# A change to a kernel

A Trainium2 kernel in raw Bass. Each change is traced through the code before it is run; then its result is given, and at the end why.

## The inputs

From the reference program:

~~~python
kernel_name = 'mk_lm_tower_d1_tok_ids512_r4_0ba816'
~~~

The reference program's inputs, by name, type and shape:

~~~text
x: int32 [8, 1024]
L0_tok_w: float32 [50257, 128]
L0_attn_Wq: float32 [128, 128]
L0_attn_Wk: float32 [128, 128]
L0_attn_Wv: float32 [128, 128]
L0_attn_Wo: float32 [128, 128]
L0_ffn_gate_w: float32 [64, 128]
L0_ffn_w1: float32 [64, 128, 64]
L0_ffn_w3: float32 [64, 128, 64]
L0_ffn_w2: float32 [64, 64, 128]
L0_ffn_sw1: float32 [128, 128]
L0_ffn_sw3: float32 [128, 128]
L0_ffn_sw2: float32 [128, 128]
~~~

## The kernel

This version passes the check below. Parts that the changes do not touch are left out, as marked.

~~~python
from contextlib import ExitStack
import concourse.bass as bass
from concourse import mybir
F32, BF16, I32, U32 = mybir.dt.float32, mybir.dt.bfloat16, mybir.dt.int32, mybir.dt.uint32
ALU = mybir.AluOpType
ACT = mybir.ActivationFunctionType
AX = mybir.AxisListType
P = 128
HEADS, HD = 8, 16
PAIRS = HEADS // 2
W = 64
EPS = 1e-5
SCALE = HD ** -0.5
MASKED = 1e30
CAP, ROUTE_SCALE = 256, 2.5
DEPTH = 4
HEAD_ROUNDS, TAIL_ROUNDS = 3, 3
GATHER, NORM1, PROJ, SCORE, VALUE, ATTN, OUTP, NORM2, GATE, ROUTE, SCATTER = range(11)
def lm_tower(nc, x, tok_w, Wq, Wk, Wv, Wo, gate_w, w1, w3, w2, sw1, sw3, sw2, out):
    BATCH, SEQ = x.shape
    E, D, H = w1.shape
    TILES = BATCH * SEQ // P
    SEQ_TILES = SEQ // P
    LOOPS = TILES // DEPTH - HEAD_ROUNDS
    EPAIRS = E // 2
    GROUPS = TILES // DEPTH
    SLOTS = E * CAP
    ROW = D + 4
    VW = 2 * HD + 1
    ZCOLS = 8 * ROW
    NO_ROW = 2 * BATCH * SEQ
    assert D == P and SEQ_TILES % 8 == 0 and 2 * H == P and E == W
    out_rows = out.rearrange("b s d -> (b s) d")
    xslots = nc.dram_tensor("xslots", [SLOTS, ROW], F32, kind="Internal").ap()
    ytok = nc.dram_tensor("ytok", [2 * BATCH * SEQ, D], F32, kind="Internal").ap()
    ctx = ExitStack()
    with ctx:
        def sb(name, shape, dt=F32):
            return ctx.enter_context(nc.sbuf_tensor(name, shape, dt))
        def sem(name):
            return ctx.enter_context(nc.semaphore(name))
        ident = sb("ident", [P, P])
        identb = sb("identb", [P, P], BF16)
        before = sb("before", [P, P], BF16)
        base = sb("base", [P, E], BF16)
        count = sb("count", [P, E], BF16)
        onesb = sb("onesb", [P, P], BF16)
        masks = sb("masks", [P, 2, 4, W], BF16)
        qscale = sb("qscale", [P, 2])
        limit_at = sb("limit_at", [P, E, 2])
# ... lines 51 to 54 left out
        neghalf = sb("neghalf", [P, 2])
        epscol = sb("epscol", [P, 2])
        zeros = sb("zeros", [P, ZCOLS])
        raw = sb("raw", [P, 4, P])
        wo_perm = sb("wo_perm", [P, P])
# ... lines 60 to 80 left out
        KT = sb("KT", [P, 2, DEPTH, W])
        QT = sb("QT", [P, 2, 2, 2, W])
        V = sb("V", [P, DEPTH, 2, PAIRS * VW])
# ... lines 84 to 92 left out
        top = sb("top", [P, 8])
        topi = sb("topi", [P, 8], U32)
        limit = sb("limit", [P, 3])
        pick = sb("pick", [P, 2, 2, E], BF16)
        rank = sb("rank", [P, 2, E])
        seat, over = sb("seat", [P, 2]), sb("over", [P, 2])
        slot = sb("slot", [P, DEPTH, 2], I32)
        xs = sb("xs", [P, DEPTH, 4, ROW])
        other = sb("other", [P, DEPTH, 4])
        row_f = sb("row_f", [P, DEPTH, 4])
        row_i = sb("row_i", [P, DEPTH, 4], I32)
        w13 = sb("w13", [P, DEPTH, 2, 2, H])
        w2s = sb("w2s", [P, DEPTH, P])
        xsT = sb("xsT", [P, 2, 4 * P])
        silu = sb("silu", [P, 2, 4, H])
        hid = sb("hid", [P, 2, 2, 2, H])
        hidT = sb("hidT", [P, 2, 2 * P])
        ys = sb("ys", [P, DEPTH, 4 * P])
        silu_sh, hid_sh = sb("silu_sh", [P, 2 * P]), sb("hid_sh", [P, 2 * P])
        wait_holder = sb("wait_holder", [P, 1])
        ysel = sb("ysel", [P, DEPTH, DEPTH, 2 * P])
        ps = ctx.enter_context(nc.psum_tensor("ps", [P, 8, 512], F32))
        def S(pair):
            return ps[:, pair, 0:2 * P]
        def PT(half):
            return ps[:, 4 + half, :]
        p_v = ps[:, 4, 0:P]
        p_xT, p_turn, p_x2T = ps[:, 6, 0:P], ps[:, 6, P:3 * P], ps[:, 6, 3 * P:4 * P]
        p_q, p_k, p_log = ps[:, 6, 0:P], ps[:, 6, P:2 * P], ps[:, 6, 2 * P:2 * P + E]
        p_wo, p_rank = ps[:, 7, 0:P], ps[:, 7, P:P + E]
        p_o = ps[:, 7, 0:2 * PAIRS * VW]
        consts_ready = sem("consts_ready")
        pool_setup = sem("pool_setup")
        dve_setup = sem("dve_setup")
        weights_in = sem("weights_in")
        ids_in = sem("ids_in")
        shared_in = sem("shared_in")
        setup_T, ids_ready, ids_T, wo_ready, act_setup = (
            sem("setup_T"), sem("ids_ready"), sem("ids_T"), sem("wo_ready"), sem("act_setup"))
        zeroed, ytok_zeroed = sem("zeroed"), sem("ytok_zeroed")
        id_picked = sem("id_picked")
        gathered = [sem(f"gathered{r}") for r in range(DEPTH)]
# ... lines 135 to 167 left out
        N_IDENT, N_POOL_SETUP, N_DVE_SETUP, N_WEIGHTS, N_ZERO = 2, 16, 16, 5, SLOTS // (P * 8)
        def place(i, u, k):
            s = DEPTH * HEAD_ROUNDS + u - k
            return DEPTH * i + s, i + s // DEPTH, s % DEPTH
        def live(t):
            return not isinstance(t, int) or 0 <= t < TILES
        def past(t, lag):
            return not isinstance(t, int) or t >= lag
        def rounds(eng, step):
            for i in range(-HEAD_ROUNDS, 0):
                for u in range(DEPTH):
                    step(i, u)
            with eng.Fori(0, LOOPS) as i:
                for u in range(DEPTH):
                    step(i, u)
            for i in range(LOOPS, LOOPS + TAIL_ROUNDS):
                for u in range(DEPTH):
                    step(i, u)
        def tile_cols(t, n=P):
            return bass.ds(t * n, n)
        def pair_rounds(eng, step, depth):
            for u in range(DEPTH):
                step(0, u)
            with eng.Fori(1, EPAIRS // DEPTH) as i:
                for u in range(DEPTH):
                    step(i, u)
            for u in range(depth - 1):
                step(EPAIRS // DEPTH, u)
        def pair_place(i, u, k):
            return DEPTH * i + (u - k), i + (u - k) // DEPTH, (u - k) % DEPTH
        def pair_live(j):
            return not isinstance(j, int) or 0 <= j < EPAIRS
        block = ctx.enter_context(nc.Block())
        @block.sync
        def _(sp):
# ... lines 203 to 207 left out
            def load_weights(j, r):
                sp.dma_start(w13[:, r, :, 0, :], w1[bass.ds(j * 2, 2)].rearrange("e d h -> d e h")).then_inc(w_in[r], 16)
                sp.dma_start(w13[:, r, :, 1, :], w3[bass.ds(j * 2, 2)].rearrange("e d h -> d e h")).then_inc(w_in[r], 16)
                sp.dma_start(w2s[:, r, :], w2[bass.ds(j * 2, 2)].rearrange("e h d -> (e h) d")).then_inc(w_in[r], 16)
            def load_slots(j, r):
                sp.dma_start(xs[:, r, :, :].rearrange("p (e i) f -> p e (i f)", e=2),
                             xslots[bass.ds(j * (2 * CAP), 2 * CAP), :].rearrange("(e p i) f -> p e (i f)", e=2, i=2)
                             ).then_inc(xs_in[r], 16)
            def step(i, u):
                t, q, r = place(i, u, NORM1)
                if live(t):
                    sp.wait_ge(gathered[r], 16 * (q + 1))
                    sp.dma_start(hres[:, tile_cols(t)], hg[:, r, :]).then_inc(res_saved[r], 16)
                t, q, r = place(i, u, GATE)
                if live(t):
                    sp.wait_ge(mix_ready, t + 3)
                    sp.dma_start(x2T_all[:, tile_cols(t)], mixT[:, r % 2, 1, :]).then_inc(x2T_saved[r % 2], 16)
                n = DEPTH * (i + HEAD_ROUNDS) + u - 1
                if isinstance(i, int) and 0 <= n < N_ZERO // 2:
                    for h in (2 * n, 2 * n + 1):
                        sp.dma_start(xslots[h * 8 * P:(h + 1) * 8 * P, :].rearrange("(p a) d -> p (a d)", p=P),
                                     zeros[:, :]).then_inc(zeroed, 16)
                n = DEPTH * (i - LOOPS) + u
                if isinstance(i, int) and 0 <= n < 8:
                    for h in (2 * n, 2 * n + 1):
                        rows = NO_ROW // 16
                        sp.dma_start(ytok[h * rows:(h + 1) * rows, :].rearrange("(p a) d -> p (a d)", p=P),
                                     zeros[:, 0:rows * D // P]).then_inc(ytok_zeroed, 16)
                if isinstance(i, int) and n == 8:
                    sp.dma_start(shared13[:, 0, :], sw1).then_inc(shared_in, 16)
                    sp.dma_start(shared13[:, 1, :], sw3).then_inc(shared_in, 16)
                    sp.dma_start(shared2[:, :], sw2).then_inc(shared_in, 16)
                    for r in range(DEPTH):
                        load_weights(r, r)
            rounds(sp, step)
            for r in range(DEPTH):
                sp.wait_ge(scattered[r], 32 * (TILES // DEPTH))
            for r in range(DEPTH):
                load_slots(r, r)
            def refill(j, r):
                if not isinstance(j, int) or j + DEPTH < EPAIRS:
                    sp.wait_ge(xsT_done, j + 1)
                    sp.wait_ge(tags_read, j + 1)
                    load_slots(j + DEPTH, r)
                if not isinstance(j, int) or 2 <= j < EPAIRS - 2:
                    sp.wait_ge(y_done, j - 1)
                    load_weights(j + 2, (r + 2) % DEPTH)
            for r in range(DEPTH):
# ... lines 256 to 261 left out
            def load_y(g, r):
                sp.dma_start(ysel[:, r, :, :],
                             ytok[bass.ds(g * (2 * DEPTH * P), 2 * DEPTH * P), :].rearrange("(n p k) d -> p n (k d)", p=P, k=2)
                             ).then_inc(y_in[r], 16)
            def store(g):
                sp.wait_ge(complete, g + 1)
                sp.dma_start(out_rows[bass.ds(g * (DEPTH * P), DEPTH * P), :].rearrange("(n p) d -> p n d", p=P),
                             hres[:, tile_cols(g, DEPTH * P)].rearrange("p (n d) -> p n d", d=D)).then_inc(stored, 16)
            for r in range(DEPTH):
                sp.wait_ge(y_out[r], 64 * (EPAIRS // DEPTH))
            for r in range(DEPTH):
                load_y(r, r)
            with sp.Fori(0, GROUPS // DEPTH - 1) as i:
                for r in range(DEPTH):
                    store(DEPTH * i + r)
                    load_y(DEPTH * (i + 1) + r, r)
            for r in range(DEPTH):
                store(GROUPS - DEPTH + r)
            sp.wait_ge(stored, 16 * GROUPS)
            sp.wait_ge(zeroed, 16 * N_ZERO)
            sp.wait_ge(ytok_zeroed, 16 * 16)
        @block.gpsimd
        def _(pool):
            done = [0]
            def link(ins):
                done[0] += 1
                ins.then_inc(pool_setup, 1)
                pool.wait_ge(pool_setup, done[0])
            link(pool.memset(ident[:, :], 0.0))
            link(pool.affine_select(out=ident[:, :], in_=ident[:, :], compare_op=ALU.not_equal, fill=1.0, base=0,
                                    pattern=[[-1, P]], channel_multiplier=1))
            assert done[0] == N_IDENT
            pool.memset(zeros[:, :], 0.0).then_inc(consts_ready, 1)
            link(pool.memset(onesb[:, :], 1.0))
            link(pool.memset(masks[:, :, :, :], 0.0))
            for half in range(2):
                rows = slice(half * W, half * W + W)
                for n, c in ((0, 2), (1, 1), (1, 2)):
                    pool.affine_select(out=masks[rows, n, c, :], in_=masks[rows, n, c, :], compare_op=ALU.is_ge,
                                       fill=MASKED, base=-1, pattern=[[1, W]], channel_multiplier=-1)
                for n, c in ((0, 0), (0, 3), (1, 0), (1, 3)):
                    ins = pool.affine_select(out=masks[rows, n, c, :], in_=masks[rows, n, c, :], compare_op=ALU.is_ge,
                                             fill=MASKED, base=0, pattern=[[-1, W]], channel_multiplier=1)
                link(ins)
            pool.wait_ge(id_picked, DEPTH)
            for r in range(DEPTH):
                pool.indirect_dma_start(out=hg[:, r, :], out_offset=None, in_=tok_w[:, :],
                                        in_offset=bass.IndirectOffsetOnAxis(ap=row_id[:, r:r + 1], axis=0)
                                        ).then_inc(gathered[r], 16)
            link(pool.memset(masks[:, 0, 1, :], MASKED))
            link(pool.affine_select(out=before[:, :], in_=onesb[:, :], compare_op=ALU.is_ge, fill=0.0, base=-1,
                                    pattern=[[1, P]], channel_multiplier=-1))
            link(pool.iota(expert_noi[:, :], pattern=[[1, E]], base=0, channel_multiplier=0))
            link(pool.iota(tagsi[:, :], pattern=[[2 * P, TILES]], base=-NO_ROW, channel_multiplier=2))
            link(pool.memset(neghalf[:, :], -0.5))
            link(pool.memset(epscol[:, :], EPS))
            link(pool.memset(limit[:, :], 0.0))
            link(pool.memset(count[:, :], 0.0))
# ... lines 320 to 322 left out
            def step(i, u):
                t, q, r = place(i, u, GATHER)
                if live(t) and past(t, DEPTH):
                    pool.wait_ge(id_picked, t + 1)
                    pool.wait_ge(xn_ready, t - DEPTH + 1)
                    pool.wait_ge(res_saved[r], 16 * q)
                t, q, r = place(i, u, SCATTER)
                if live(t):
                    pool.wait_ge(slot_ready, t + 1)
                    if isinstance(t, int) and t == 0:
                        pool.wait_ge(zeroed, 16 * N_ZERO)
                a, _, ar = place(i, u, NORM1)
                b, _, _ = place(i, u, NORM2)
                if live(a) or live(b):
# ... lines 337 to 339 left out
                    if live(b):
                        pool.wait_ge(aggr2, b + 1)
                    pool.tensor_tensor(rs[:, ar % 2, 0, lo:hi], mv[:, ar % 2, lo:hi, 1], epscol[:, lo:hi],
                                       ALU.add).then_inc(var_ready, 1)
                    pool.wait_ge(var_ready, a + 1)
                    pool.tensor_tensor(rs[:, ar % 2, 1, lo:hi], rs[:, ar % 2, 0, lo:hi], neghalf[:, lo:hi],
                                       ALU.pow).then_inc(rstd, 1)
                t, q, r = place(i, u, SCATTER)
                if live(t):
                    pool.wait_ge(rank_done, t + 1)
                    pool.tensor_tensor(count[:, :], count[:, :], pick[:, r % 2, 0, :], ALU.add).then_inc(counted_first, 1)
                    pool.wait_ge(counted_first, t + 1)
                    pool.tensor_tensor(count[:, :], count[:, :], pick[:, r % 2, 1, :], ALU.add).then_inc(counted, 1)
                t, q, r = place(i, u, GATHER)
                if live(t) and past(t, DEPTH):
                    pool.indirect_dma_start(out=hg[:, r, :], out_offset=None, in_=tok_w[:, :],
                                            in_offset=bass.IndirectOffsetOnAxis(ap=row_id[:, r:r + 1], axis=0)
                                            ).then_inc(gathered[r], 16)
                t, q, r = place(i, u, SCATTER)
                if live(t):
                    for k in range(2):
                        pool.indirect_dma_start(out=xslots[:, :],
                                                out_offset=bass.IndirectOffsetOnAxis(ap=slot[:, r, k:k + 1], axis=0),
                                                in_=x2[:, r, :], in_offset=None, bounds_check=SLOTS - 1,
                                                oob_is_err=False).then_inc(scattered[r], 16)
            rounds(pool, step)
            pool.wait_ge(ytok_zeroed, 16 * 16)
            pool.engine_nop().then_inc(held, 1)
            with pool.Fori(0, EPAIRS // DEPTH) as i:
                for r in range(DEPTH):
                    j = DEPTH * i + r
                    pool.wait_ge(held, j + 1)
                    pool.wait_ge(row_ready, j + 1)
                    pool.wait_ge(y_ready, 2 * (j + 1))
                    pool.tensor_tensor(wait_holder[:, :], neghalf[:, 0:1], epscol[:, 0:1], ALU.add).then_inc(held, 1)
                    for n in range(4):
                        pool.indirect_dma_start(out=ytok[:, :],
                                                out_offset=bass.IndirectOffsetOnAxis(ap=row_i[:, r, n:n + 1], axis=0),
                                                in_=ys[:, r, n * P:(n + 1) * P], in_offset=None, bounds_check=NO_ROW - 1,
                                                oob_is_err=False).then_inc(y_out[r], 16)
        @block.tensor
        def _(pe):
            pe.wait_ge(pool_setup, N_IDENT)
            pe.wait_ge(ids_ready, 1)
            pe.transpose(ps[:, 3, 0:TILES], ids_f[:, :], ident[0:TILES, 0:TILES]).then_inc(ids_T, 1)
            pe.wait_ge(weights_in, 16 * N_WEIGHTS)
# ... lines 386 to 393 left out
            def score(i, u, half):
                t, q, r = place(i, u, SCORE)
                if not live(t):
                    return
                pe.wait_ge(qk_ready, t + 1)
                c = 4 * W
                if r == 0:
                    start = (t % SEQ_TILES == 0) if isinstance(t, int) else (i & 1)
                    c = 4 * W - start * (4 * W)
                pairs = (2 * half, 2 * half + 1)
                for pair in pairs:
                    pe.matmul(S(pair), identb[:, :], masks[:, :, :, :].rearrange("p n w k -> p (n w k)")[:, bass.ds(c, 4 * W)], start=True, stop=False)
                for blk in range(2):
                    last = r if blk else (r - 1) % DEPTH
                    for pair in pairs:
                        rows = slice(32 * pair, 32 * pair + 32)
                        keys = KT[rows, :, :, :].rearrange("p f t k -> p (f t) k")[:, r:DEPTH + last + 1:DEPTH + last - r, :]
                        mm = pe.matmul(S(pair)[:, blk * P:(blk + 1) * P],
                                       QT[rows, r % 2, blk, :, :].rearrange("p a q -> p (a q)"), keys,
                                       start=False, stop=(blk == 1))
                mm.then_inc(s_done[half], 1)
            def turn_probs(t, r, half):
                pe.wait_ge(p_ready[half], t + 1)
                if past(t, 1):
                    pe.wait_ge(pT_ready[half], t)
                for n in range(4):
                    mm = pe.transpose(PT(half)[:, n * P:(n + 1) * P], prob[:, r % 2, half, n * P:(n + 1) * P], ident[:, :])
                mm.then_inc(pT_done[half], 1)
# ... lines 422 to 484 left out
                    if live(h):
                        pe.wait_ge(rank_read, h + 1)
                    pe.wait_ge(v_ready, e + 1)
                    for half in range(2):
                        pe.wait_ge(pT_ready[half], e + 1)
                        for n in range(2):
                            for blk in range(2):
                                pair = 2 * half + n
                                o0 = (blk * PAIRS + pair) * VW
                                k0 = (2 * n + blk) * P
                                mm = pe.matmul(p_o[:, o0:o0 + VW], probT[:, half, k0:k0 + P],
                                               V[:, er, blk, pair * VW:(pair + 1) * VW], start=True, stop=True)
                    mm.then_inc(o_done, 1)
            rounds(pe, step)
            pe.wait_ge(attn_ready, TILES)
            pe.wait_ge(shared_in, 48)
            for b in range(2):
                pe.wait_ge(x2T_saved[b], 16 * (TILES // 2))
            def pair_step(i, u):
                j, q, r = pair_place(i, u, 0)
                if pair_live(j):
                    pe.wait_ge(xs_in[r], 16 * (q + 1))
                    if past(j, 2):
                        pe.wait_ge(xsT_ready, j - 1)
                    for s in range(4):
                        mm = pe.transpose(ps[:, r % 2, s * P:(s + 1) * P], xs[:, r, s, 0:D], ident[:, :])
                    mm.then_inc(xsT_done, 1)
                j, q, r = pair_place(i, u, 1)
                if pair_live(j):
                    pe.wait_ge(sh_hid_ready, j + 1)
                    for n in range(2):
                        mm = pe.matmul(ps[:, 7, n * P:(n + 1) * P], hid_sh[:, n * P:(n + 1) * P], shared2[:, :],
                                       start=True, stop=True)
                    mm.then_inc(sh_done, 1)
                    pe.wait_ge(w_in[r], 48 * (q + 1))
                    pe.wait_ge(xsT_ready, j + 1)
                    if past(j, 2):
                        pe.wait_ge(hid_ready, j - 1)
                    for s in range(4):
                        mm = pe.matmul(ps[:, 2 + r % 2, s * P:(s + 1) * P], xsT[:, r % 2, s * P:(s + 1) * P],
                                       w13[:, r, s // 2, :, :], start=True, stop=True)
                    mm.then_inc(up_done, 1)
                j, q, r = pair_place(i, u, 0)
                if pair_live(j):
                    if past(j, 1):
                        pe.wait_ge(sh_added, j)
                    for n in range(2):
                        mm = pe.matmul(ps[:, 7, n * 2 * P:(n + 1) * 2 * P], shared13[:, n, :], x2T_all[:, tile_cols(j, 2 * P)],
                                       start=True, stop=True)
                    mm.then_inc(sh_up_done, 1)
                j, q, r = pair_place(i, u, 2)
                if pair_live(j):
                    pe.wait_ge(hid_ready, j + 1)
                    if past(j, 1):
                        pe.wait_ge(hidT_ready, j)
                    for n in range(2):
                        mm = pe.transpose(ps[:, 4, n * P:(n + 1) * P],
                                          hid[:, r % 2, n, :, :].rearrange("p e h -> p (e h)"), ident[:, :])
                    mm.then_inc(hidT_done, 1)
                j, q, r = pair_place(i, u, 3)
                if pair_live(j):
                    pe.wait_ge(hidT_ready, j + 1)
                    if past(j, 1):
                        pe.wait_ge(y_ready, 2 * j)
                    for n in range(2):
                        for e in range(2):
                            rows = slice(e * H, (e + 1) * H)
                            c = (r % 2) * 2 * P + n * P
                            mm = pe.matmul(ps[:, 5 + e, c:c + P], hidT[rows, r % 2, n * P:(n + 1) * P],
                                           w2s[rows, r, :], start=True, stop=True)
                    mm.then_inc(y_done, 1)
            pair_rounds(pe, pair_step, 4)
        @block.vector
        def _(dve):
            done = [0]
            def mark(ins):
                done[0] += 1
                ins.then_inc(dve_setup, 1)
            def link(ins):
                mark(ins)
                dve.wait_ge(dve_setup, done[0])
            dve.wait_ge(ids_in, 16)
            dve.tensor_copy(ids_f[:, :], ids_i[:, :]).then_inc(ids_ready, 1)
            dve.wait_ge(ids_T, 1)
            mark(dve.tensor_copy(idsT[:, :], ps[:, 3, 0:TILES]))
            dve.tensor_copy(row_id[:, :], ps[:, 3, 0:DEPTH]).then_inc(id_picked, DEPTH)
            dve.wait_ge(weights_in, 16 * N_WEIGHTS)
            dve.tensor_copy(wo_perm[:, :].rearrange("o (a b d) -> o a b d", a=2, b=PAIRS),
                            raw[:, 3, :].rearrange("o (b a d) -> o a b d", a=2, b=PAIRS)).then_inc(wo_ready, 1)
            mark(dve.memset(V[:, :, :, :], 1.0))
            mark(dve.memset(KT[:, :, :, :], 0.0))
# ... lines 576 to 592 left out
            def row_low(t, r, half):
                if live(t):
                    dve.wait_ge(s_done[half], t + 1)
                    scores = ps[:, 2 * half:2 * half + 2, 0:2 * P].rearrange("p n (b k) -> p n b k", b=2)
                    dve.tensor_reduce(low[:, r % 2, 2 * half:2 * half + 2, :], scores, AX.X, ALU.min
                                      ).then_inc(low_ready[half], 1)
            def step(i, u):
# ... lines 600 to 605 left out
                ab = ar % 2
                if live(gt) and past(gt, DEPTH):
                    dve.wait_ge(gathered[gr], 16 * gq)
                    dve.tensor_copy(row_id[:, gr:gr + 1], idsT[:, bass.ds(gt, 1)]).then_inc(id_picked, 1)
                if live(at):
                    dve.wait_ge(gathered[ar], 16 * (aq + 1))
# ... lines 612 to 636 left out
                if live(et):
# ... lines 638 to 640 left out
                    for a in range(2):
                        rows = slice(a * W, (a + 1) * W)
                        ins = dve.tensor_tensor(
                            attn[rows, er % 2, :, a * W:(a + 1) * W].rearrange("p b (g d) -> p b g d", d=HD),
                            o[rows, :, :, a * HD:(a + 1) * HD],
                            rr[rows].unsqueeze(3).to_broadcast([W, 2, PAIRS, HD]), ALU.mult)
                    ins.then_inc(attn_ready, 1)
                if live(t):
# ... lines 649 to 691 left out
                    dve.wait_ge(over_ready, h + 1)
                    dve.scalar_tensor_tensor(slot[:, hr, :], over[:, :], float(2 * SLOTS), seat[:, :], ALU.mult,
                                             ALU.add).then_inc(slot_ready, 1)
                row_low(st, sr, 1)
            rounds(dve, step)
            dve.wait_ge(top_saved, TILES)
            dve.reciprocal(best_all[:, :], top_all[:, :]).then_inc(gains, 1)
            dve.wait_ge(gains, 1)
            best = best_all[:, :].rearrange("p (t k) -> p t k", k=2)
            dve.scalar_tensor_tensor(sum_all[:, :], best[:, :, 0], -1e-20, best[:, :, 1], ALU.add, ALU.add).then_inc(gains, 1)
            dve.wait_ge(gains, 2)
            dve.reciprocal(inv_all[:, :], sum_all[:, :]).then_inc(gains, 1)
            dve.wait_ge(gains, 3)
            dve.scalar_tensor_tensor(gain_all[:, :].rearrange("p (t k) -> p t k", k=2), best, ROUTE_SCALE,
                                     inv_all[:, :].unsqueeze(2).to_broadcast([P, TILES, 2]), ALU.mult, ALU.mult
                                     ).then_inc(gains, 1)
            dve.wait_ge(gains, 4)
            limit_at_flat = limit_at[:, :, :].rearrange("p e i -> p (e i)")
            def pair_step(i, u):
                j, q, r = pair_place(i, u, 0)
                if pair_live(j):
                    dve.wait_ge(xs_in[r], 16 * (q + 1))
                    dve.tensor_tensor(other[:, r, :], xs[:, r, :, D + 1], limit_at_flat[:, tile_cols(j, 4)],
                                      ALU.not_equal).then_inc(other_ready, 1)
                j, q, r = pair_place(i, u, 1)
                if pair_live(j):
                    dve.wait_ge(sh_done, j + 1)
                    dve.tensor_tensor(hres[:, tile_cols(j, 2 * P)], ps[:, 7, 0:2 * P], hres[:, tile_cols(j, 2 * P)],
                                      ALU.add).then_inc(sh_added, 1)
                j, q, r = pair_place(i, u, 0)
                if pair_live(j):
                    dve.wait_ge(other_ready, j + 1)
                    dve.scalar_tensor_tensor(row_f[:, r, :], other[:, r, :], float(NO_ROW), xs[:, r, :, D], ALU.add,
                                             ALU.add).then_inc(tags_read, 1)
                j, q, r = pair_place(i, u, 1)
                if pair_live(j):
                    b = r % 2
                    up = ps[:, 2 + b, :].rearrange("p (s a h) -> p s a h", s=4, a=2)
                    dve.wait_ge(silu_ready, j + 1)
                    if past(j, 2):
                        dve.wait_ge(hidT_done, j - 1)
                    dve.tensor_tensor(hid[:, b, :, :, :].rearrange("p n e h -> p e n h"),
                                      up[:, :, 1, :].rearrange("p (e n) h -> p e n h", e=2),
                                      silu[:, b, :, :].rearrange("p (e n) h -> p e n h", e=2),
                                      ALU.mult).then_inc(hid_ready, 1)
                j, q, r = pair_place(i, u, 0)
                if pair_live(j):
                    dve.wait_ge(sh_silu_ready, j + 1)
                    dve.tensor_tensor(hid_sh[:, :], ps[:, 7, 2 * P:4 * P], silu_sh[:, :], ALU.mult).then_inc(sh_hid_ready, 1)
                j, q, r = pair_place(i, u, 3)
                if pair_live(j):
                    dve.wait_ge(tags_read, j + 1)
                    if past(j, DEPTH):
                        dve.wait_ge(y_out[r], 64 * q)
                    dve.tensor_copy(row_i[:, r, :], row_f[:, r, :]).then_inc(row_ready, 1)
                    dve.wait_ge(y_done, j + 1)
                    dve.tensor_copy(ys[:, r, 0:2 * P], ps[:, 5, (r % 2) * 2 * P:(r % 2 + 1) * 2 * P]).then_inc(y_ready, 1)
            pair_rounds(dve, pair_step, 4)
            dve.wait_ge(sh_added, EPAIRS)
            with dve.Fori(0, GROUPS // DEPTH) as i:
                for r in range(DEPTH):
                    g = DEPTH * i + r
                    dve.wait_ge(y_in[r], 16 * (i + 1))
                    for k in range(2):
                        if k:
                            dve.wait_ge(first_added, g + 1)
                        for n in range(DEPTH):
                            t = DEPTH * g + n
                            ins = dve.scalar_tensor_tensor(hres[:, tile_cols(t)], ysel[:, r, n, k * P:(k + 1) * P],
                                                           gain_all[:, bass.ds(2 * t + k, 1)], hres[:, tile_cols(t)],
                                                           ALU.mult, ALU.add)
                        ins.then_inc(complete if k else first_added, 1)
        @block.scalar
        def _(act):
            act.wait_ge(setup_T, 1)
            for n, wT in enumerate((WqT, WkT, WvT)):
                ins = act.copy(wT[:, :], ps[:, 0, n * P:(n + 1) * P])
            ins.then_inc(act_setup, 1)
            act.wait_ge(dve_setup, N_DVE_SETUP)
            def exps(t, r, half):
                if live(t):
                    act.wait_ge(low_ready[half], t + 1)
                    for n in range(2):
                        pair = 2 * half + n
                        for blk in range(2):
                            k0 = (2 * n + blk) * P
                            ins = act.activation(prob[:, r % 2, half, k0:k0 + P], S(pair)[:, blk * P:(blk + 1) * P], ACT.Exp,
                                                 bias=low[:, r % 2, pair, blk:blk + 1], scale=-1.0)
                    ins.then_inc(p_ready[half], 1)
            def copy_pT(i, u, half):
                t, q, r = place(i, u, VALUE)
                if live(t):
                    act.wait_ge(pT_done[half], t + 1)
                    if past(t, 1):
                        act.wait_ge(o_done, t)
                    act.copy(probT[:, half, :], PT(half)).then_inc(pT_ready[half], 1)
            def step(i, u):
# ... lines 789 to 809 left out
                if live(f) or live(g):
                    ins = None
                    if live(f):
                        for a in range(2):
                            rows = slice(a * W, (a + 1) * W)
                            ins = act.copy(mixT[rows, fr % 2, 0, :].rearrange("p (b q) -> p b q", b=2),
                                           p_turn[rows].rearrange("p (b a q) -> p b a q", b=2, a=2)[:, :, a, :])
                    if live(g):
                        ins = act.copy(mixT[:, fr % 2, 1, :], p_x2T)
# ... lines 819 to 827 left out
                    act.wait_ge(qk_done, c + 1)
                    if past(c, 2):
                        act.wait_ge(s_done[1], c - 1)
                    for a in range(2):
                        act.activation(QT[:, cr % 2, :, a, :], p_q.rearrange("p (b q) -> p b q", b=2), ACT.Identity,
                                       scale=qscale[:, a:a + 1])
                    act.copy(KT[:, :, cr, :], p_k.rearrange("p (f k) -> p f k", f=2)).then_inc(qk_ready, 1)
                if live(g):
                    act.activation(elog[:, gr % 2, :], p_log, ACT.Exp, scale=-1.0).then_inc(elog_ready, 1)
                if live(c):
                    act.wait_ge(v_done, c + 1)
                    if past(c, DEPTH - 1):
                        act.wait_ge(o_done, c - DEPTH + 2)
                    for rows, r, blk in ((slice(0, P), cr, 1), (slice(0, W), cr, 0), (slice(W, P), (cr + 1) % DEPTH, 0)):
                        ins = act.copy(V[rows, r, blk, :].rearrange("p (g c) -> p g c", c=VW)[:, :, 0:2 * HD],
                                       p_v[rows].rearrange("p (g c) -> p g c", c=2 * HD))
                    ins.then_inc(v_ready, 1)
                exps(d, dr, 1)
            rounds(act, step)
            def pair_step(i, u):
                j, q, r = pair_place(i, u, 0)
                if pair_live(j):
                    act.wait_ge(xsT_done, j + 1)
                    if past(j, 2):
                        act.wait_ge(up_done, j - 1)
                    act.copy(xsT[:, r % 2, :], ps[:, r % 2, :]).then_inc(xsT_ready, 1)
                j, q, r = pair_place(i, u, 1)
                if pair_live(j):
                    act.wait_ge(up_done, j + 1)
                    if past(j, 2):
                        act.wait_ge(hid_ready, j - 1)
                    act.activation(silu[:, r % 2, :, :],
                                   ps[:, 2 + r % 2, :].rearrange("p (s a h) -> p s a h", s=4, a=2)[:, :, 0, :],
                                   ACT.Silu).then_inc(silu_ready, 1)
                j, q, r = pair_place(i, u, 0)
                if pair_live(j):
                    act.wait_ge(sh_up_done, j + 1)
                    if past(j, 1):
                        act.wait_ge(sh_hid_ready, j)
                    act.activation(silu_sh[:, :], ps[:, 7, 0:2 * P], ACT.Silu).then_inc(sh_silu_ready, 1)
                j, q, r = pair_place(i, u, 2)
                if pair_live(j):
                    act.wait_ge(hidT_done, j + 1)
                    if past(j, 2):
                        act.wait_ge(y_done, j - 1)
                    act.copy(hidT[:, r % 2, :], ps[:, 4, 0:2 * P]).then_inc(hidT_ready, 1)
                j, q, r = pair_place(i, u, 3)
                if pair_live(j):
                    act.wait_ge(y_done, j + 1)
                    if past(j, DEPTH):
                        act.wait_ge(y_out[r], 64 * q)
                    act.copy(ys[:, r, 2 * P:4 * P], ps[:, 6, (r % 2) * 2 * P:(r % 2 + 1) * 2 * P]).then_inc(y_ready, 1)
            pair_rounds(act, pair_step, 4)
_INS = ['x', 'L0_tok_w', 'L0_attn_Wq', 'L0_attn_Wk', 'L0_attn_Wv', 'L0_attn_Wo', 'L0_ffn_gate_w', 'L0_ffn_w1',
        'L0_ffn_w3', 'L0_ffn_w2', 'L0_ffn_sw1', 'L0_ffn_sw3', 'L0_ffn_sw2']
_OUTS = [((8, 1024, 128), 'float32')]
def kernel(**inputs):
    import numpy as _np
    import concourse.bacc as _bacc
    from concourse import mybir as _mybir
    from concourse.bass_utils import run_bass_kernel_spmd as _run
    nc = _bacc.Bacc("TRN2", target_bir_lowering=False, num_devices=1)
    arrays, args = {}, []
    for name in _INS:
        a = _np.ascontiguousarray(inputs[name])
        arrays[f"in_{name}_dram"] = a
        args.append(nc.dram_tensor(f"in_{name}_dram", a.shape, _mybir.dt.from_np(a.dtype), kind="ExternalInput").ap())
    for i, (shape, dtype) in enumerate(_OUTS):
        dt = _mybir.dt.from_np(_np.dtype(dtype))
        args.append(nc.dram_tensor(f"out_{i}_dram", shape, dt, kind="ExternalOutput").ap())
    lm_tower(nc, *args)
    r = _run(nc, [arrays], core_ids=[0])
    return r.results[0]["out_0_dram"]
~~~

## The check

Each version is built for the chip and then run in the instruction-level simulator with its race detector on. The run must end, and the outputs must be finite and agree with the reference within bounds. A version can fail by a data race, a semaphore race, a deadlock, NaN or inf, wrong values, a read of memory that it has not written, or a refusal by the build. The simulator fills memory that was never written with NaN and refuses most reads of bytes that still belong to an earlier tile.

## Change 1, to the kernel above

~~~diff
--- before.py
+++ after.py
@@ -16,6 +16,8 @@
 DEPTH = 4
 HEAD_ROUNDS, TAIL_ROUNDS = 3, 3
 GATHER, NORM1, PROJ, SCORE, VALUE, ATTN, OUTP, NORM2, GATE, ROUTE, SCATTER = range(11)
+LOAD, UP, TURN, DOWN = range(4)
+SHARED = 3
 def lm_tower(nc, x, tok_w, Wq, Wk, Wv, Wo, gate_w, w1, w3, w2, sw1, sw3, sw2, out):
     BATCH, SEQ = x.shape
     E, D, H = w1.shape
@@ -27,8 +29,10 @@
     SLOTS = E * CAP
     ROW = D + 4
     VW = 2 * HD + 1
+    NO_ROW = 2 * BATCH * SEQ
+    ZERO_ROUNDS = LOOPS + TAIL_ROUNDS
+    YROWS = NO_ROW // ZERO_ROUNDS
     ZCOLS = 8 * ROW
-    NO_ROW = 2 * BATCH * SEQ
     assert D == P and SEQ_TILES % 8 == 0 and 2 * H == P and E == W
     out_rows = out.rearrange("b s d -> (b s) d")
     xslots = nc.dram_tensor("xslots", [SLOTS, ROW], F32, kind="Internal").ap()
@@ -109,7 +113,7 @@
         hidT = sb("hidT", [P, 2, 2 * P])
         ys = sb("ys", [P, DEPTH, 4 * P])
         silu_sh, hid_sh = sb("silu_sh", [P, 2 * P]), sb("hid_sh", [P, 2 * P])
-        wait_holder = sb("wait_holder", [P, 1])
+        wait_holder, warm = sb("wait_holder", [P, 1]), sb("warm", [P, 1])
         ysel = sb("ysel", [P, DEPTH, DEPTH, 2 * P])
         ps = ctx.enter_context(nc.psum_tensor("ps", [P, 8, 512], F32))
         def S(pair):
@@ -227,13 +231,10 @@
                     for h in (2 * n, 2 * n + 1):
                         sp.dma_start(xslots[h * 8 * P:(h + 1) * 8 * P, :].rearrange("(p a) d -> p (a d)", p=P),
                                      zeros[:, :]).then_inc(zeroed, 16)
-                n = DEPTH * (i - LOOPS) + u
-                if isinstance(i, int) and 0 <= n < 8:
-                    for h in (2 * n, 2 * n + 1):
-                        rows = NO_ROW // 16
-                        sp.dma_start(ytok[h * rows:(h + 1) * rows, :].rearrange("(p a) d -> p (a d)", p=P),
-                                     zeros[:, 0:rows * D // P]).then_inc(ytok_zeroed, 16)
-                if isinstance(i, int) and n == 8:
+                if u == 0 and not (isinstance(i, int) and i < 0):
+                    sp.dma_start(ytok[bass.ds(i * YROWS, YROWS), :].rearrange("(p a) d -> p (a d)", p=P),
+                                 zeros[:, 0:YROWS * D // P]).then_inc(ytok_zeroed, 16)
+                if isinstance(i, int) and i == -1 and u == DEPTH - 1:
                     sp.dma_start(shared13[:, 0, :], sw1).then_inc(shared_in, 16)
                     sp.dma_start(shared13[:, 1, :], sw3).then_inc(shared_in, 16)
                     sp.dma_start(shared2[:, :], sw2).then_inc(shared_in, 16)
@@ -279,7 +280,7 @@
                 store(GROUPS - DEPTH + r)
             sp.wait_ge(stored, 16 * GROUPS)
             sp.wait_ge(zeroed, 16 * N_ZERO)
-            sp.wait_ge(ytok_zeroed, 16 * 16)
+            sp.wait_ge(ytok_zeroed, 16 * ZERO_ROUNDS)
         @block.gpsimd
         def _(pool):
             done = [0]
@@ -363,7 +364,7 @@
                                                 in_=x2[:, r, :], in_offset=None, bounds_check=SLOTS - 1,
                                                 oob_is_err=False).then_inc(scattered[r], 16)
             rounds(pool, step)
-            pool.wait_ge(ytok_zeroed, 16 * 16)
+            pool.wait_ge(ytok_zeroed, 16 * ZERO_ROUNDS)
             pool.engine_nop().then_inc(held, 1)
             with pool.Fori(0, EPAIRS // DEPTH) as i:
                 for r in range(DEPTH):
@@ -501,7 +502,7 @@
             for b in range(2):
                 pe.wait_ge(x2T_saved[b], 16 * (TILES // 2))
             def pair_step(i, u):
-                j, q, r = pair_place(i, u, 0)
+                j, q, r = pair_place(i, u, LOAD)
                 if pair_live(j):
                     pe.wait_ge(xs_in[r], 16 * (q + 1))
                     if past(j, 2):
@@ -509,13 +510,15 @@
                     for s in range(4):
                         mm = pe.transpose(ps[:, r % 2, s * P:(s + 1) * P], xs[:, r, s, 0:D], ident[:, :])
                     mm.then_inc(xsT_done, 1)
-                j, q, r = pair_place(i, u, 1)
+                j, q, r = pair_place(i, u, SHARED + 1)
                 if pair_live(j):
                     pe.wait_ge(sh_hid_ready, j + 1)
                     for n in range(2):
                         mm = pe.matmul(ps[:, 7, n * P:(n + 1) * P], hid_sh[:, n * P:(n + 1) * P], shared2[:, :],
                                        start=True, stop=True)
                     mm.then_inc(sh_done, 1)
+                j, q, r = pair_place(i, u, UP)
+                if pair_live(j):
                     pe.wait_ge(w_in[r], 48 * (q + 1))
                     pe.wait_ge(xsT_ready, j + 1)
                     if past(j, 2):
@@ -524,7 +527,7 @@
                         mm = pe.matmul(ps[:, 2 + r % 2, s * P:(s + 1) * P], xsT[:, r % 2, s * P:(s + 1) * P],
                                        w13[:, r, s // 2, :, :], start=True, stop=True)
                     mm.then_inc(up_done, 1)
-                j, q, r = pair_place(i, u, 0)
+                j, q, r = pair_place(i, u, SHARED)
                 if pair_live(j):
                     if past(j, 1):
                         pe.wait_ge(sh_added, j)
@@ -532,7 +535,7 @@
                         mm = pe.matmul(ps[:, 7, n * 2 * P:(n + 1) * 2 * P], shared13[:, n, :], x2T_all[:, tile_cols(j, 2 * P)],
                                        start=True, stop=True)
                     mm.then_inc(sh_up_done, 1)
-                j, q, r = pair_place(i, u, 2)
+                j, q, r = pair_place(i, u, TURN)
                 if pair_live(j):
                     pe.wait_ge(hid_ready, j + 1)
                     if past(j, 1):
@@ -541,7 +544,7 @@
                         mm = pe.transpose(ps[:, 4, n * P:(n + 1) * P],
                                           hid[:, r % 2, n, :, :].rearrange("p e h -> p (e h)"), ident[:, :])
                     mm.then_inc(hidT_done, 1)
-                j, q, r = pair_place(i, u, 3)
+                j, q, r = pair_place(i, u, DOWN)
                 if pair_live(j):
                     pe.wait_ge(hidT_ready, j + 1)
                     if past(j, 1):
@@ -553,7 +556,7 @@
                             mm = pe.matmul(ps[:, 5 + e, c:c + P], hidT[rows, r % 2, n * P:(n + 1) * P],
                                            w2s[rows, r, :], start=True, stop=True)
                     mm.then_inc(y_done, 1)
-            pair_rounds(pe, pair_step, 4)
+            pair_rounds(pe, pair_step, SHARED + 2)
         @block.vector
         def _(dve):
             done = [0]
@@ -708,22 +711,22 @@
             dve.wait_ge(gains, 4)
             limit_at_flat = limit_at[:, :, :].rearrange("p e i -> p (e i)")
             def pair_step(i, u):
-                j, q, r = pair_place(i, u, 0)
+                j, q, r = pair_place(i, u, LOAD)
                 if pair_live(j):
                     dve.wait_ge(xs_in[r], 16 * (q + 1))
                     dve.tensor_tensor(other[:, r, :], xs[:, r, :, D + 1], limit_at_flat[:, tile_cols(j, 4)],
                                       ALU.not_equal).then_inc(other_ready, 1)
-                j, q, r = pair_place(i, u, 1)
+                j, q, r = pair_place(i, u, SHARED + 1)
                 if pair_live(j):
                     dve.wait_ge(sh_done, j + 1)
                     dve.tensor_tensor(hres[:, tile_cols(j, 2 * P)], ps[:, 7, 0:2 * P], hres[:, tile_cols(j, 2 * P)],
                                       ALU.add).then_inc(sh_added, 1)
-                j, q, r = pair_place(i, u, 0)
+                j, q, r = pair_place(i, u, LOAD)
                 if pair_live(j):
                     dve.wait_ge(other_ready, j + 1)
                     dve.scalar_tensor_tensor(row_f[:, r, :], other[:, r, :], float(NO_ROW), xs[:, r, :, D], ALU.add,
                                              ALU.add).then_inc(tags_read, 1)
-                j, q, r = pair_place(i, u, 1)
+                j, q, r = pair_place(i, u, UP)
                 if pair_live(j):
                     b = r % 2
                     up = ps[:, 2 + b, :].rearrange("p (s a h) -> p s a h", s=4, a=2)
@@ -734,11 +737,11 @@
                                       up[:, :, 1, :].rearrange("p (e n) h -> p e n h", e=2),
                                       silu[:, b, :, :].rearrange("p (e n) h -> p e n h", e=2),
                                       ALU.mult).then_inc(hid_ready, 1)
-                j, q, r = pair_place(i, u, 0)
+                j, q, r = pair_place(i, u, SHARED)
                 if pair_live(j):
                     dve.wait_ge(sh_silu_ready, j + 1)
                     dve.tensor_tensor(hid_sh[:, :], ps[:, 7, 2 * P:4 * P], silu_sh[:, :], ALU.mult).then_inc(sh_hid_ready, 1)
-                j, q, r = pair_place(i, u, 3)
+                j, q, r = pair_place(i, u, DOWN)
                 if pair_live(j):
                     dve.wait_ge(tags_read, j + 1)
                     if past(j, DEPTH):
@@ -746,7 +749,7 @@
                     dve.tensor_copy(row_i[:, r, :], row_f[:, r, :]).then_inc(row_ready, 1)
                     dve.wait_ge(y_done, j + 1)
                     dve.tensor_copy(ys[:, r, 0:2 * P], ps[:, 5, (r % 2) * 2 * P:(r % 2 + 1) * 2 * P]).then_inc(y_ready, 1)
-            pair_rounds(dve, pair_step, 4)
+            pair_rounds(dve, pair_step, SHARED + 2)
             dve.wait_ge(sh_added, EPAIRS)
             with dve.Fori(0, GROUPS // DEPTH) as i:
                 for r in range(DEPTH):
@@ -844,14 +847,15 @@
                     ins.then_inc(v_ready, 1)
                 exps(d, dr, 1)
             rounds(act, step)
+            act.activation(warm[:, :], epscol[:, 0:1], ACT.Silu)
             def pair_step(i, u):
-                j, q, r = pair_place(i, u, 0)
+                j, q, r = pair_place(i, u, LOAD)
                 if pair_live(j):
                     act.wait_ge(xsT_done, j + 1)
                     if past(j, 2):
                         act.wait_ge(up_done, j - 1)
                     act.copy(xsT[:, r % 2, :], ps[:, r % 2, :]).then_inc(xsT_ready, 1)
-                j, q, r = pair_place(i, u, 1)
+                j, q, r = pair_place(i, u, UP)
                 if pair_live(j):
                     act.wait_ge(up_done, j + 1)
                     if past(j, 2):
@@ -859,25 +863,25 @@
                     act.activation(silu[:, r % 2, :, :],
                                    ps[:, 2 + r % 2, :].rearrange("p (s a h) -> p s a h", s=4, a=2)[:, :, 0, :],
                                    ACT.Silu).then_inc(silu_ready, 1)
-                j, q, r = pair_place(i, u, 0)
+                j, q, r = pair_place(i, u, SHARED)
                 if pair_live(j):
                     act.wait_ge(sh_up_done, j + 1)
                     if past(j, 1):
                         act.wait_ge(sh_hid_ready, j)
                     act.activation(silu_sh[:, :], ps[:, 7, 0:2 * P], ACT.Silu).then_inc(sh_silu_ready, 1)
-                j, q, r = pair_place(i, u, 2)
+                j, q, r = pair_place(i, u, TURN)
                 if pair_live(j):
                     act.wait_ge(hidT_done, j + 1)
                     if past(j, 2):
                         act.wait_ge(y_done, j - 1)
                     act.copy(hidT[:, r % 2, :], ps[:, 4, 0:2 * P]).then_inc(hidT_ready, 1)
-                j, q, r = pair_place(i, u, 3)
+                j, q, r = pair_place(i, u, DOWN)
                 if pair_live(j):
                     act.wait_ge(y_done, j + 1)
                     if past(j, DEPTH):
                         act.wait_ge(y_out[r], 64 * q)
                     act.copy(ys[:, r, 2 * P:4 * P], ps[:, 6, (r % 2) * 2 * P:(r % 2 + 1) * 2 * P]).then_inc(y_ready, 1)
-            pair_rounds(act, pair_step, 4)
+            pair_rounds(act, pair_step, SHARED + 2)
 _INS = ['x', 'L0_tok_w', 'L0_attn_Wq', 'L0_attn_Wk', 'L0_attn_Wv', 'L0_attn_Wo', 'L0_ffn_gate_w', 'L0_ffn_w1',
         'L0_ffn_w3', 'L0_ffn_w2', 'L0_ffn_sw1', 'L0_ffn_sw3', 'L0_ffn_sw2']
 _OUTS = [((8, 1024, 128), 'float32')]
~~~

### Trace

1. Hunks in order.
- New stage names LOAD, UP, TURN, DOWN = 0..3 and SHARED = 3.
- `NO_ROW` moved up; `ZERO_ROUNDS` and `YROWS` added.
- New `warm` [P, 1] in SBUF.
- SP: zeroing of `ytok` moved from the tail into rounds i >= 0. The `shared13`/`shared2` and first weight loads move to i = -1, u = 3.
- Waits on `ytok_zeroed` in SP and Pool become `16 * ZERO_ROUNDS`.
- PE, DVE and ACT: shared-expert stages move from 0 and 1 to 3 and 4 (bank 7, `hid_sh`, `silu_sh`, `sh_*` semaphores). The others keep their numbers. `pair_rounds` depth goes from 4 to 5.
- ACT: one Silu of `epscol` into `warm` after `rounds`.

2. Constants. BATCH 8 and SEQ 1024 give TILES = 64 and LOOPS = 64 // 4 - 3 = 13. With E = 64, EPAIRS = 32 and SLOTS = 16384. NO_ROW = 16384, ZERO_ROUNDS = 13 + 3 = 16, YROWS = 1024. `LOOPS` is assigned before the new lines, and `NO_ROW` before its new use. Names resolve.

3. Does zeroing cover `ytok` exactly? The guard `u == 0 and not (isinstance(i, int) and i < 0)` fires once in each of 13 loop trips, i = 0..12, and for i = 13, 14, 15. Rows are 1024i..1024i+1023, the last ending at 16383. The source is `zeros[:, 0:1024]`, while `zeros` has ZCOLS = 8 * 132 = 1056 columns. The destination per partition is 8 rows of 128, also 1024 elements. Full coverage, matching shapes.

4. Counts: 16 DMAs of 16 make 256 = `16 * ZERO_ROUNDS`. Could a partial count satisfy a wait? The Trainium skill on DMA warns about transfers in flight sharing one semaphore. Both waits here ask for the grand total, so every engine of every transfer must have posted. Pool waits 256 before `engine_nop` and every `ytok` scatter, so no zero write can land after a scatter. `load_y` follows `y_out` totals. Closed.

5. Who fills `zeros` before SP reads it? Pool's memset increments `consts_ready`; the SP wait is probably in the left-out lines 203-207 (partly left out: step). The xslots DMAs, n = 0..15 in pairs during rounds -3 to -1, read the same `zeros` earlier on SP, so the moved reads begin later than reads that already existed. No earlier read is introduced.

6. Weight loads moved to i = -1. Destinations `w13`, `w2s`, `shared13`, `shared2`. `w13` and `w2s` have their own tensors and are read only in pair steps. Declarations of the shared ones are left out; their printed users are only the shared matmuls. `w_in[r]` reaches 48 for q = 0. The refill for j = 2 loads pair 4 into slot 0 after `y_done >= 1`, when pair 0's up and down matmuls are both done: PE's MATMULs complete in order. PE waits 96 for pair 4, and only pair 0's and pair 4's three DMAs each contribute. The second group cannot start before the first was fully waited for. `shared_in` is waited at 48. Closed.

7. `warm`: input `epscol[:, 0:1]`, output [P, 1] fp32 in SBUF, on ScalarE. Legal form, the same default bias as the existing Silu calls. Is `epscol` visible to ACT? Pool's `link(pool.memset(epscol...))` waits for completion before the rstd work. The normalised tiles depend on `rstd`, and PE and ACT consume them; the DVE lines that wait are left out, but ACT waits `qk_done` for all 64 tiles. Data cannot get there without rstd. Later accesses of `epscol` are reads. `warm` has no reader and no other writer. Growth is one tiny tensor. Closed.

8. Tail length. Steps 0-3 are static, `Fori(1, 8)` gives steps 4..31, and the tail is range(4) at i = 8, steps 32..35. Stage 4 at step 35 gives j = 31, the last pair; at step 32 j = 28. SHARED at steps 32..34 gives 29..31, and at 35 gives 32, which `pair_live` rejects. All 32 pairs run in all stages.

9. First dynamic trip i = 1, u = 0. `pair_place(i, 0, 4)` gives j = 4i - 4 = 0, so no negative column. Stage 4 has no `past`. SHARED gives j = 1, and dynamic `past(j, 1)` is true: correct, since j = 1. Step 3 gives the static j = 0, which skips the wait. At i = 7, u = 3, stage 4 has j = 27. DOWN is unchanged: at j = 1, q = 0 and `y_out >= 0` is harmless. Indices hold.

10. Bank 7 at middle step s = 10. PE: shared down j = 6 waits `sh_hid_ready >= 7`. That came after ACT's silu of pair 6 read columns 0:256 and DVE read 256:512 at step 9. It writes 0:256 and increments `sh_done` to 7. DVE adds after `sh_done >= 7`, making `sh_added` 7. PE SHARED j = 7 waits `sh_added >= 7` before writing 0:512. ACT reads after `sh_up_done >= 8`, and DVE reads after `sh_silu_ready >= 8`. Each access is chained to the one before, so no two engines meet in the bank.

11. Single buffers. `silu_sh`: ACT j = 7 waits `sh_hid_ready >= 7`, so DVE's pair 6 read is finished. `hid_sh`: DVE j = 7 at step 10 has no direct wait of its own against PE's read of pair 6. The same step's earlier stage 4 did `dve.wait_ge(sh_done, j + 1)` with j = 6, value 7. This closes the write after read. At step 3, j = 0 has no predecessor.

12. Splitting PE's block removed `sh_hid_ready` from in front of UP for the same pair. Did UP depend on it? UP j waits `w_in`, `xsT_ready >= j+1` and `hid_ready >= j-1`. DVE's hid multiply waits `silu_ready`, so both readers of bank 2 + r%2 are covered. `xsT` reuse is held by `up_done`, `hid` by `hidT_done`, `hidT` by `y_done`, bank 4 by `hidT_ready`, banks 5 and 6 by `y_ready >= 2j`. None rests on the shared chain.

13. Phase change: bank 7 held `p_o`, `p_wo` and `p_rank`. The first shared write is now step 3, after PE's `xs_in` waits. `xs_in` follows all `scattered` totals, which follow slot computation and hence DVE's rank reads. Banks 0-3 are held by `attn_ready >= 64`. Later than before, so covered.

14. Deadlock at step s. PE's shared down needs DVE step s-1 SHARED, which needs ACT step s-1 SHARED, which needs PE step s-1 SHARED. PE SHARED at s needs DVE's stage 4 at s, which needs `sh_done` just issued by PE at s, plus `xs_in` for pair s. That load was issued in refill(s-4), held by `tags_read >= s-3` and by refill(s-5)'s `y_done >= s-6`, all from earlier steps. DVE before it has step s-1 DOWN, needing `y_done >= s-3`, PE step s-1. PE TURN needs `hid_ready` from DVE s-1; PE DOWN needs `hidT_ready` from ACT s-1. ACT TURN needs PE TURN of the same step, behind waits already satisfied. Every edge goes to an earlier point; no cycle.

15. `hres` for pair j is now added at step j+4, once. `dve.wait_ge(sh_added, EPAIRS)` reaches 32 before the combine loop reads it. `row_f[r]` for pair j is written at step j and the previous user j-4 read it at step j-1 on DVE's in-order queue, with the `other_ready` wait between. Values unchanged.

16. Weighing: no fault found. The riskiest new access is the overlapped `hid_sh` rewrite and bank 7 reuse at stages 3 and 4, closed by `dve.wait_ge(sh_done, j + 1)` and `pe.wait_ge(sh_added, j)`. Residual risk lies in left-out SP setup and shared-weight declarations. The forecast is a pass.

Verdict before the run: it passes the check (chance of passing: 90 in 100).

### Result

The version passed the check.

## Why change 1 passed

A near version deadlocked:

~~~text
DeadlockException: Deadlock detected!
simulate(): machine quiescent with 16 timeline(s) still parked — deadlock:
  Core 0: PE waits for DVE, DVE waits for ACT, ACT waits for PE.
  The program has branches, so an instruction said to be still to come may never run.
  Core 0: PE is stuck at I-2180 (Matmult, kernel.py:542): hid_ready (Sem188) is 0 and must be >= 1. DVE I-3424 (TensorTensor, kernel.py:734) woul
~~~

From that version to this one:

~~~diff
--- before.py
+++ after.py
@@ -518,4 +518,6 @@
                                        start=True, stop=True)
                     mm.then_inc(sh_done, 1)
+                j, q, r = pair_place(i, u, UP)
+                if pair_live(j):
                     pe.wait_ge(w_in[r], 48 * (q + 1))
                     pe.wait_ge(xsT_ready, j + 1)
~~~

PE runs its blocks in program order, so a pair's UP block must be issued ahead of that pair's TURN; here each step's UP block is for pair s-1. TURN in the same step handles pair s-2 behind `pe.wait_ge(hid_ready, j + 1)`. The change moves the shared down-projection to `SHARED + 1`, and the UP matmuls used to share that block's `j, q, r`. The added `j, q, r = pair_place(i, u, UP)` with its own `if pair_live(j):` keeps UP at stage 1.

The near version lacks exactly these two lines. There UP inherits j from stage 4. Counting from the code, pair 0's up matmuls would be issued only at step 4, while PE reaches TURN for pair 0 at step 2. Its wait needs `hid_ready` 1, and the message shows it at 0.

DVE's multiply waits `silu_ready`. ACT's Silu waits `up_done`. PE would increment that only behind the wait it is stuck at. This matches "PE waits for DVE, DVE waits for ACT, ACT waits for PE".

The rule comes from the code, and the message confirms it: a wait on an in-order queue cannot depend on an instruction issued later on that queue. In the passing version UP for pair 0 is issued at step 1, ahead of TURN at step 2.

The trace in hindsight. The forecast was right. Step 14 decided it: "PE TURN needs `hid_ready` from DVE s-1", every edge going to an earlier point. Step 12 treated the split of UP from the shared block, but asked only about buffer reuse, not that the new `pair_place` keeps UP ahead of TURN.

Step 5 is false in "n = 0..15 in pairs": the guard `0 <= n < N_ZERO // 2` with N_ZERO = 16 gives n = 0..7, and h runs 0..15. Its conclusion stands.

Step 5's `consts_ready` wait, step 6's shared-weight declarations, step 7's path from `rstd` to `qk_done` and step 13's rank reads rest partly on left-out lines. The pass settles those doubts for the simulator only; a chip run is not run.

To carry over. When a software-pipelined block is moved to another stage, check that code which shared its stage indices gets its own, and that on each in-order engine a pair's producer is still issued before the wait that depends on it.
